# A change to a kernel

A Trainium2 kernel in raw Bass. Each change is traced through the code before it is run; then its result is given, and at the end why.

## The inputs

From the reference program:

~~~python
kernel_name = 'mk_perceiver_d1_seqx_r2_420c5b'
~~~

The reference program's inputs, by name, type and shape:

~~~text
x: float32 [8, 64, 512]
ctx_1024: float32 [8, 1601, 512]
L0_xattn_Wq: float32 [512, 512]
L0_xattn_Wk: float32 [512, 512]
L0_xattn_Wv: float32 [512, 512]
L0_xattn_gru_wih: float32 [1536, 512]
L0_xattn_gru_whh: float32 [1536, 512]
L0_xattn_gru_bih: float32 [1536]
L0_xattn_gru_bhh: float32 [1536]
L0_xattn_slot_norm_w: float32 [512]
L0_xattn_input_norm_w: float32 [512]
L0_attn_Wqkv: float32 [1536, 512]
L0_attn_bqkv: float32 [1536]
L0_attn_Wo: float32 [512, 512]
L0_attn_bo: float32 [512]
L0_ffn_router_w: float32 [512, 8]
L0_ffn_router_b: float32 [8]
L0_ffn_routed_w1: float32 [8, 512, 256]
L0_ffn_routed_w3: float32 [8, 512, 256]
L0_ffn_routed_w2: float32 [8, 256, 512]
L0_ffn_shared_w1: float32 [2, 512, 256]
L0_ffn_shared_w3: float32 [2, 512, 256]
L0_ffn_shared_w2: float32 [2, 256, 512]
~~~

## The kernel

This version passes the check below. Parts that the changes do not touch are left out, as marked.

~~~python
from contextlib import ExitStack
import concourse.bass as bass
from concourse import mybir
F32 = mybir.dt.float32
F16 = mybir.dt.float16
BF16 = mybir.dt.bfloat16
I32 = mybir.dt.int32
ALU = mybir.AluOpType
ACT = mybir.ActivationFunctionType
AX = mybir.AxisListType.X
P = 128
B, K, D, M = 8, 64, 512, 1601
DC = D // P
# ... lines 14 to 17 left out
ITERS = 3
# ... lines 19 to 21 left out
ROWS = B * K
RT = ROWS // P
WS = 128.0
# ... lines 25 to 29 left out
HD = D // HC
HG = HC // 4
NJ = 3 * HG
GB = 8
HEAD_SCALE = float(HD) ** -0.5
NE, NS = 8, 2
# ... lines 36 to 41 stand in the diff
    def __call__(self, ins):
        self.n += 1
        ins.then_inc(self.sem, 1)
        return self.n
    def after(self, n):
        self.eng.wait_ge(self.sem, self.base + n)
def rsqrt(dve, st, v, y, t):
    st.after(st(dve.tensor_scalar(y.bitcast(I32), v.bitcast(I32), -0.5, MAGIC, ALU.mult, ALU.add)))
    for _ in range(3):
# ... lines 51 to 53 left out
def root_seed(dve, st, v, y, ready):
    dve.tensor_scalar(y.bitcast(I32), v.bitcast(I32), -0.5, MAGIC, ALU.mult, ALU.add).then_inc(ready, 1)
# ... lines 56 to 74 left out
def normalise(dve, st, src, dst, mv, small, ready):
    var, rstd, tmp = (small[:, j] for j in range(3))
    st.after(st(dve.tensor_scalar(var, mv[:, :, 1], LN_EPS, None, ALU.add)))
    rsqrt(dve, st, var, rstd, tmp)
    for t in range(RT):
        dve.tensor_scalar(dst[:, t], src[:, t], mv[:, t, 0:1], rstd[:, t:t + 1], ALU.subtract,
                          ALU.mult).then_inc(ready, 1)
def split_passes(lhs, rhs):
    return [(lhs(0), rhs(0)), (lhs(0), rhs(1)), (lhs(1), rhs(0))]
def words(buf):
    return buf[:].rearrange("p c m -> p (c m)").bitcast(F32)
# ... lines 86 to 95 left out
def recurrence(nc, c, dram, slots, rows, big, e):
    cleared = []
    with ExitStack() as ctx:
        def sb(name, shape, dt=F32):
            return ctx.enter_context(nc.sbuf_tensor(name, shape, dt))
        def sem(name):
            cleared.append(nc.alloc_semaphore(name=name))
            return cleared[-1]
# ... lines 104 to 118 left out
        ctxT = big.ctxT
# ... lines 120 to 174 left out
        consts_done, picks, zeroed = sem("consts_done"), sem("picks"), sem("zeroed")
# ... lines 176 to 178 left out
        folded, folded_f32, folded_hi, folded_lo = (sem(n) for n in ("folded", "folded_f32", "folded_hi", "folded_lo"))
# ... lines 180 to 198 left out
        updated, u_split, gated = sems("updated"), sems("u_split"), sems("gated")
        rz_tanh, cand_sum, cand_tanh, h_new = sems("rz_tanh"), sems("cand_sum"), sems("cand_tanh"), sems("h_new")
        dve_done, pool_done = sem("s_dve_done"), sem("s_pool_done")
        NF = DC + DC * 3
        ROUNDS = ITERS * PAIRS + 1
# ... lines 204 to 225 left out
        block = ctx.enter_context(nc.Block())
        @block.sync
        def _(sp):
# ... lines 229 to 268 left out
            for g, (first, end, highs, lows) in enumerate(((0, 16, 9, 7), (16, 2 * GC, GC, GC))):
# ... lines 270 to 274 left out
                sp.dma_start_transpose(whhT[:, first:end].rearrange("p a c m -> p (a c) m"),
                                       whh_halves[:, first:end].rearrange("p s d -> p (s d)")).then_inc(whh_turned[g], 16)
            sp.wait_ge(folded, NF)
# ... lines 278 to 291 left out
            sp.dma_start(rows, dram.x.rearrange("b k d -> (b k) d").rearrange("(t p) d -> p t d", p=P)).then_inc(big.x_in, 16)
            for n in range(2):
                sp.wait_ge(stored[n], 16 * (PAIRS - 1))
            sp.dma_start(slots[:, 0:RT - 1].rearrange("p t c r -> p (t c r)"),
                         res_d[:, 0:RT - 1].rearrange("p t c n k -> p (t c n k)")).then_inc(big.res_in, 16)
            sp.wait_ge(scored[0], PAIRS * ITERS)
# ... lines 298 to 305 stand in the diff
                pool.dma_start(vec_rows[at:at + DC, :], src.rearrange("(c p) -> c p", p=P)).then_inc(vec_in, 16)
            pool.memset(c.ident32[:], 0.0).then_inc(consts_done, 1)
            pool.memset(c.ones32[:], 1.0).then_inc(consts_done, 1)
            pool.memset(bias_rows, 0.0).then_inc(zeroed, 1)
            pool.wait_ge(consts_done, 2)
            pool.affine_select(out=c.ident32[:], in_=c.ident32[:], compare_op=ALU.not_equal, fill=1.0,
                               base=0, pattern=[[-1, P]], channel_multiplier=1).then_inc(consts_done, 1)
            pool.memset(tail[:], 0.0).then_inc(zeroed, 1)
            pool.wait_ge(zeroed, 2)
            bih, bhh = (b.rearrange("(c p) -> c p", p=P) for b in (dram.gru_bih, dram.gru_bhh))
            for half in range(2):
                at = 32 * half
                for dst, src in ((0, bih[0:2 * DC]), (2 * DC, bhh[0:2 * DC]), (4 * DC, bhh[2 * DC:GC]), (5 * DC, bih[2 * DC:GC])):
                    pool.dma_start(bias_rows[at + dst:at + dst + src.shape[0], :], src).then_inc(bias_in, 16)
# ... lines 320 to 322 left out
            for part, (first, others) in enumerate(((0, (2 * DC, 32, 32 + 2 * DC)), (4 * DC, (32 + 4 * DC,)))):
                pool.tensor_copy(c.pick[:, part], one_of(first)).then_inc(picks, 1)
# ... lines 325 to 352 left out
        def _(act):
# ... lines 354 to 365 left out
            def turned_block(t):
                act.wait_ge(turned, t + 1)
                act.activation(wihT[:, 0, :, t * P:(t + 1) * P], turn_bank(t).rearrange("p (c g) -> p c g", c=DC), ACT.Copy,
                               scale=WS).then_inc(turned_hi, 1)
            def x_out(t):
# ... lines 371 to 729 left out
        def _(pe):
            def turn(t):
                if t % DC == 0:
                    pe.wait_ge(wih_in[t // DC], 16)
                if t >= 4:
                    pe.wait_ge(turned_lo, t - 3)
                for dc in range(DC):
                    mm = pe.transpose(turn_bank(t)[:, dc * P:(dc + 1) * P], wih_raw[:, t, dc * P:(dc + 1) * P], c.ident32[:])
                mm.then_inc(turned, 1)
# ... lines 739 to 782 left out
            def hidden(n, a, b):
                chunks([gate_cols(n, g) for g in range(a, b)],
                       lambda i, dc, o: whhT[:, (whh_lo_at if i else whh_hi_at)(a + o), dc], hs[n], False)
# ... lines 786 to 828 left out
            def one_round(r):
                both = r + 1 < ROUNDS
# ... lines 831 to 888 left out
    nc.clear_and_free_semaphores(cleared)
    nc.all_engine_barrier()
def wqkv_rows(big):
    return words(big.ctxT[0])[:, 0:NJ * D].rearrange("p (j d) -> p j d", j=NJ)
def load_wqkv(sp, dram, big):
    w_rows = dram.Wqkv.rearrange("(i ii s e) d -> ii s e i d", i=HG, ii=4, s=3)
# ... lines 895 to 901 stand in the diff
        def sem(name):
            return ctx.enter_context(nc.semaphore("p_" + name))
        bank = ctx.enter_context(nc.psum_tensor("p_bank", [P, 8, 512], F32))
        xn = slots.rearrange("p t c r -> p t (c r)")
        xT = sb("p_xT", [P, 2, DC, ROWS], F16)
        raw = wqkv_rows(big)
        wo_raw = sb("p_wo_raw", [P, DC, D])
        bias_rows = sb("p_bias_rows", [NJ, P])
        bias = sb("p_bias", [P, NJ])
# ... lines 911 to 916 stand in the diff
                "turned_hi", "turned_lo", "b_turned", "b_out", "projected", "proj_out", "moved", "dve_done"))
        def turned_dst(j, part):
            if j < NJ:
                return wT[:, part, :, j * P:(j + 1) * P]
            return woT[:, part, :, (j - NJ) * P:(j - NJ + 1) * P]
        b_rows = dram.bqkv.rearrange("(i ii s e) -> s i ii e", i=HG, ii=4, s=3)
        AHEAD = DC
        block = ctx.enter_context(nc.Block())
# ... lines 925 to 935 stand in the diff
                act.dma_start(bias_rows[HG * s:HG * s + HG, :].rearrange("i (ii e) -> i ii e", ii=4),
                              b_rows[s]).then_inc(b_in, 16)
            def turned_high(j):
                act.wait_ge(turned, j + 1)
                act.activation(turned_dst(j, 0), bank[:, 4 + j % 4, :].rearrange("p (c g) -> p c g", c=DC),
                               ACT.Copy, scale=WS).then_inc(turned_hi, 1)
            for j in range(AHEAD):
                turned_high(j)
            for t in range(RT):
                act.wait_ge(x_turned, t + 1)
                act.copy(xT[:, 0, :, t * P:(t + 1) * P], bank[:, t, :].rearrange("p (c r) -> p c r", c=DC)).then_inc(x_hi, 1)
            act.wait_ge(b_out, 1)
            for j in range(NJ):
                turned_high(j + AHEAD)
                act.wait_ge(projected, j + 1)
                act.activation(raw[:, j, :], bank[:, j % 4, :], ACT.Identity, bias=bias[:, j:j + 1],
                               scale=1.0 / WS).then_inc(proj_out, 1)
        @block.vector
        def _(dve):
            st = Steps(dve, dve_done)
            dve.wait_ge(big.x_in, 16)
# ... lines 957 to 961 left out
            def turned_low(j):
                dve.wait_ge(turned_hi, j + 1)
                dve.scalar_tensor_tensor(turned_dst(j, 1), bank[:, 4 + j % 4, :].rearrange("p (c g) -> p c g", c=DC),
                                         WS, turned_dst(j, 0), ALU.mult, ALU.subtract).then_inc(turned_lo, 1)
# ... lines 966 to 976 left out
        def _(pe):
# ... lines 978 to 983 left out
            def turn(j):
                if j >= 4:
                    pe.wait_ge(turned_lo, j - 3)
                if j == NJ:
                    pe.wait_ge(wo_in, 16)
                src = raw[:, j] if j < NJ else wo_raw[:, j - NJ]
                for dc in range(DC):
                    mm = pe.transpose(bank[:, 4 + j % 4, dc * P:(dc + 1) * P], src[:, dc * P:(dc + 1) * P], c.ident32[:])
                mm.then_inc(turned, 1)
# ... lines 993 to 1014 left out
def head_attention(nc, c, dram, slots, rows, folded, woT, big, ex):
    qT, kT, vT = folded
    with ExitStack() as ctx:
        def sb(name, shape, dt=F32):
            return ctx.enter_context(nc.sbuf_tensor(name, shape, dt))
        def sem(name):
            return ctx.enter_context(nc.semaphore("t_" + name))
# ... lines 1022 to 1024 left out
        yb = ctx.enter_context(nc.psum_tensor("t_y", [P, 512], F32))
# ... lines 1026 to 1044 left out
        block = ctx.enter_context(nc.Block())
        @block.sync
        def _(sp):
            for ii in range(4):
                sp.dma_start(vT[:, ii:HC:4, :], wqkv_rows(big)[32 * ii:32 * ii + 32, 2 * HG:3 * HG, :]).then_inc(v_moved, 16)
            sp.dma_start(bo_row[:], dram.bo.partition_broadcast(P)).then_inc(bo_in, 16)
            for t in range(RT):
                sp.wait_ge(vals_out, 4 * (t + 1))
                for ii in range(4):
                    sp.dma_start(valsT[32 * ii:32 * ii + 32, :, t * P:(t + 1) * P],
                                 vals[:, ii:HC:4, t * P:(t + 1) * P]).then_inc(moved[t], 16)
        @block.gpsimd
        def _(pool):
            pool.memset(prob, 0.0).then_inc(zeroed, 1)
# ... lines 1059 to 1169 left out
        def _(pe):
# ... lines 1171 to 1195 left out
            def values(k):
# ... lines 1197 to 1205 left out
            def project(t):
                pe.wait_ge(vals_lo, t + 1)
                if t >= 1:
                    pe.wait_ge(y_out, t)
# ... lines 1210 to 1214 left out
                mm.then_inc(y_done, 1)
            scores(0)
            scores(1)
            for k in range(B):
# ... lines 1219 to 1221 left out
                    scores(k + 2)
                if k >= 4 and k % 2 == 0:
                    project((k - 4) // 2)
# ... lines 1225 to 1237 stand in the diff
            return ctx.enter_context(nc.sbuf_tensor(name, shape, dt))
# ... lines 1239 to 1422 stand in the diff
                    mm = pe.transpose(yb[:, t, dc * P:(dc + 1) * P], xn[:, t, dc * P:(dc + 1) * P], c.ident32[:])
                mm.then_inc(x_turned, 1)
            pe.wait_ge(x_out, RT)
# ... lines 1426 to 1490 stand in the diff
                     Wqkv, bqkv, Wo, bo, router_w, router_b, routed_w1, routed_w3, routed_w2,
                     shared_w1, shared_w3, shared_w2, out):
    dram = Named()
    dram.x, dram.ctx, dram.Wq, dram.Wk, dram.Wv = x, ctx_1024, Wq, Wk, Wv
    dram.gru_wih, dram.gru_whh, dram.gru_bih, dram.gru_bhh = gru_wih, gru_whh, gru_bih, gru_bhh
    dram.slot_norm_w, dram.input_norm_w = slot_norm_w, input_norm_w
    dram.Wqkv, dram.bqkv, dram.Wo, dram.bo = Wqkv, bqkv, Wo, bo
    dram.router_w, dram.router_b = router_w, router_b
    dram.routed, dram.shared = (routed_w1, routed_w3, routed_w2), (shared_w1, shared_w3, shared_w2)
    with ExitStack() as ctx:
        def sb(name, shape, dt):
            return ctx.enter_context(nc.sbuf_tensor(name, shape, dt))
        def sem(name):
            return ctx.enter_context(nc.semaphore(name))
        c = Named()
        c.ident32, c.ones32 = sb("ident32", [P, P], F32), sb("ones32", [P, P], F32)
        c.bias16 = sb("bias16", [P, P], F16)
        c.pick = sb("pick", [P, 2, 2 * DC], F16)
        big = Named()
        big.ctxT = [sb(f"ctxT{n}", [P, HALVES * DC, P], F16) for n in range(2)]
        big.last = sb("unit2", [P, HALVES, D], F16)
        in_last = big.last[:].rearrange("p s d -> p (s d)").bitcast(F32)
        rows = in_last[:, 0:RT * D].rearrange("p (t d) -> p t d", t=RT)
        slots = in_last[:, RT * D:2 * RT * D].rearrange("p (t c r) -> p t c r", t=RT, c=DC)
        big.wqkv_in = sem("wqkv_in")
# ... lines 1516 to 1526 stand in the diff
            wqkvT = folded[2][:].rearrange("p c t -> p (c t)").bitcast(F16)[:, 0:2 * DC * G3]\
# ... lines 1528 to 1534 stand in the diff
        'L0_xattn_gru_bih', 'L0_xattn_gru_bhh', 'L0_xattn_slot_norm_w', 'L0_xattn_input_norm_w', 'L0_attn_Wqkv',
        'L0_attn_bqkv', 'L0_attn_Wo', 'L0_attn_bo', 'L0_ffn_router_w', 'L0_ffn_router_b', 'L0_ffn_routed_w1',
        'L0_ffn_routed_w3', 'L0_ffn_routed_w2', 'L0_ffn_shared_w1', 'L0_ffn_shared_w3', 'L0_ffn_shared_w2']
_OUTS = [((8, 64, 512), 'float32')]
def kernel(**inputs):
# ... lines 1540 to 1545 left out
    for name in _INS:
        a = _np.ascontiguousarray(inputs[name])
        arrays[f"in_{name}_dram"] = a
        args.append(nc.dram_tensor(f"in_{name}_dram", a.shape, _mybir.dt.from_np(a.dtype), kind="ExternalInput").ap())
    for i, (shape, dtype) in enumerate(_OUTS):
        dt = _mybir.dt.from_np(_np.dtype(dtype))
        args.append(nc.dram_tensor(f"out_{i}_dram", shape, dt, kind="ExternalOutput").ap())
    perceiver_kernel(nc, *args)
    r = _run(nc, [arrays], core_ids=[0])
    got = tuple(r.results[0][f"out_{i}_dram"] for i in range(len(_OUTS)))
    return got[0]
~~~

## The check

Each version is built for the chip and then run in the instruction-level simulator with its race detector on. The run must end, and the outputs must be finite and agree with the reference within bounds. A version can fail by a data race, a semaphore race, a deadlock, NaN or inf, wrong values, a read of memory that it has not written, or a refusal by the build. The simulator fills memory that was never written with NaN and refuses most reads of bytes that still belong to an earlier tile. The race detector takes semaphore waits and drains, with what follows from them, as order. Queue order serves between TensorE's matmuls and transposes, except in the row-tile case below; on another engine it does not order a compute instruction's write after an earlier compute instruction's read, whatever the distance. It also counts as data races, when nothing orders them, two engines on one PSUM bank and 32-partition quadrant, reads included; two matmuls from different row tiles of one tiling mode into one bank and quadrant; and two Pool instructions in which different Q7 cores both read or both write the same 16 partitions, the cores being counted from each operand's start partition. A wait on an engine's compute instruction covers its earlier compute instructions. Most reads of SBUF or PSUM bytes last written under another tensor's name are refused, padding included.

## Change 1, to the kernel above

~~~diff
--- before.py
+++ after.py
@@ -36,6 +36,8 @@
 HH = 2
 GS = 4.0
 MAGIC = 1597463007.0
+CHUNKS = DC + HH
+NB = (2 * ROWS) // P + NE - 1
 class Steps:
     def __init__(self, eng, sem):
         self.eng, self.sem, self.base, self.n = eng, sem, 0, 0
@@ -298,8 +300,7 @@
             load_wqkv(sp, dram, big)
             sp.wait_ge(scored[1], PAIRS * ITERS)
             for n in range(NS):
-                load_w13(sp, dram.shared, n, e, n)
-                load_w2(sp, dram.shared, n, e, n)
+                load_expert(sp, dram.shared, n, e.raw[n], e.shared_in[n])
         @block.gpsimd
         def _(pool):
             for at, src in ((0, dram.slot_norm_w), (DC, dram.input_norm_w)):
@@ -895,7 +896,7 @@
     for s in range(3):
         for ii in range(4):
             sp.dma_start(wqkv_rows(big)[32 * ii:32 * ii + 32, HG * s:HG * s + HG, :], w_rows[ii, s]).then_inc(big.wqkv_in, 16)
-def project_qkv(nc, c, dram, slots, rows, folded, wT, woT, big):
+def project_qkv(nc, c, dram, slots, rows, folded, wT, woT, big, e):
     with ExitStack() as ctx:
         def sb(name, shape, dt=F32):
             return ctx.enter_context(nc.sbuf_tensor(name, shape, dt))
@@ -911,6 +912,8 @@
         stats = sb("p_stats", [P, RT, 6])
         mv = sb("p_mv", [P, RT, 2])
         small = sb("p_small", [P, 3, RT])
+        nothing = sb("p_nothing", [P, 2 * D], F16)
+        cleared = sem("cleared")
         wo_in, b_in, h_rows, x_rows, xn_ready, x_turned, x_hi, x_lo, turned, turned_hi, turned_lo, \
             b_turned, b_out, projected, proj_out, moved, dve_done = (sem(n) for n in (
                 "wo_in", "b_in", "h_rows", "x_rows", "xn_ready", "x_turned", "x_hi", "x_lo", "turned",
@@ -925,11 +928,16 @@
         @block.sync
         def _(sp):
             sp.dma_start(wo_raw[:], dram.Wo.rearrange("(c p) d -> p c d", p=P)).then_inc(wo_in, 16)
+            sp.wait_ge(cleared, 1)
+            sp.dma_start(e.xg_d.rearrange("(b p) d -> p b d", p=P), nothing[:].unsqueeze(1).to_broadcast([P, NB, 2 * D])).then_inc(e.zeroed, 16)
             for s in range(2):
                 sp.wait_ge(proj_out, HG * (s + 1))
                 for ii in range(4):
                     sp.dma_start(folded[s][:, ii:HC:4, :], raw[32 * ii:32 * ii + 32, HG * s:HG * s + HG, :]).then_inc(moved, 16)
             sp.wait_ge(moved, 8 * 16)
+        @block.gpsimd
+        def _(pool):
+            pool.memset(nothing[:], 0.0).then_inc(cleared, 1)
         @block.scalar
         def _(act):
             for s in range(3):
@@ -1225,13 +1233,12 @@
                 values(k)
             project(RT - 2)
             project(RT - 1)
-def load_w13(eng, weights, ex, e, slot):
+def load_expert(eng, weights, ex, dst, landed):
     for j in range(2):
-        src = weights[j][bass.ds(ex, 1)].rearrange("a (c p) n -> (a p) c n", p=P)
-        eng.dma_start(e.raw[:, slot, j].rearrange("p (c n) -> p c n", c=src.shape[1]), src).then_inc(e.w13_in[slot], 16)
-def load_w2(eng, weights, ex, e, slot):
-    src = weights[2][bass.ds(ex, 1)].rearrange("a (c p) n -> (a p) c n", p=P)
-    eng.dma_start(e.raw[:, slot, 2].rearrange("p (c n) -> p c n", c=src.shape[1]), src).then_inc(e.w2_in[slot], 16)
+        eng.dma_start(dst[:, 0:DC * D].rearrange("p (c n) -> p c n", c=DC)[:, :, j * HH * P:(j + 1) * HH * P],
+                      weights[j][ex].rearrange("(c p) n -> p c n", p=P)).then_inc(landed, 16)
+    eng.dma_start(dst[:, DC * D:CHUNKS * D].rearrange("p (c n) -> p c n", c=HH),
+                  weights[2][ex].rearrange("(c p) n -> p c n", p=P)).then_inc(landed, 16)
 def experts(nc, c, dram, rows, out, e):
     with ExitStack() as ctx:
         def sb(name, shape, dt=F32):
@@ -1239,184 +1246,311 @@
         def sem(name):
             return ctx.enter_context(nc.semaphore("e_" + name))
         yb = ctx.enter_context(nc.psum_tensor("e_y", [P, RT, D], F32))
-        hid = ctx.enter_context(nc.psum_tensor("e_hid", [P, 2, HH, ROWS], F32))
-        xn = sb("e_xn", [P, RT, D])
-        xT = sb("e_xT", [P, DC, ROWS])
-        xs = sb("e_xs", [P, 2, DC, ROWS], F16)
+        hid = ctx.enter_context(nc.psum_tensor("e_hid", [P, 2, D], F32))
+        gTb = ctx.enter_context(nc.psum_tensor("e_gTb", [P, D], F32))
+        route = ctx.enter_context(nc.psum_tensor("e_route", [P, D], F32))
+        wall = sb("e_wall", [P, 2 * CHUNKS * NE + 3, D], F16)
+        ws = sb("e_ws", [P, NS, 2, CHUNKS, D], F16)
+        in_0, in_1, in_2 = e.free
+        xn, xT = (in_0[:, j * RT * D:(j + 1) * RT * D] for j in range(2))
+        xn, xT = xn.rearrange("p (t d) -> p t d", t=RT), xT.rearrange("p (c r) -> p c r", c=DC)
+        x16 = in_0[:, 2 * RT * D:3 * RT * D].bitcast(F16).rearrange("p (t i d) -> p t i d", t=RT, i=2)
+        shared_raw = e.raw
+        got = in_1[:, 0:2 * RT * D].rearrange("p (j t d) -> p j t d", j=2, t=RT)
+        ysb = in_1[:, 2 * RT * D:3 * RT * D].rearrange("p (b d) -> p b d", b=RT)
+        xs = in_2[:, 0:RT * D].bitcast(F16).rearrange("p (i c r) -> p i c r", i=2, c=DC)
+        xg = in_2[:, RT * D:2 * RT * D].bitcast(F16).rearrange("p (b c r) -> p b c r", b=4, c=2 * DC)
+        g32 = in_2[:, 2 * RT * D:2 * RT * D + 2 * HH * P].rearrange("p (b h) -> p b h", b=2)
+        th = in_0[:, 3 * RT * D:].rearrange("p (b h) -> p b h", b=2)
+        gs = in_1[:, 3 * RT * D:].bitcast(F16).rearrange("p (b i h r) -> p b i h r", b=2, i=2, h=HH)
         small = sb("e_small", [P, 3, RT])
         rw = sb("e_rw", [P, DC, NE])
         rb_row = sb("e_rb_row", [P, NE])
         rank = sb("e_rank", [P, NE])
-        lg = sb("e_lg", [P, RT, NE])
-        key = sb("e_key", [P, RT, NE])
-        pick1 = sb("e_pick1", [P, RT, NE])
-        pick2 = sb("e_pick2", [P, RT, NE])
-        rest = sb("e_rest", [P, RT, NE])
+        lg, key, rest, place, both = (sb("e_" + n, [P, RT, NE]) for n in ("lg", "key", "rest", "place", "both"))
+        pick = [sb(f"e_pick{j}", [P, RT, NE]) for j in range(2)]
         col = sb("e_col", [P, 4, RT])
-        gT = sb("e_gT", [NE, 2, ROWS], F16)
-        sel = sb("e_sel", [NE, NE, P], F16)
-        gate_row = sb("e_gate_row", [P, NE, ROWS])
-        raw = e.raw
-        ws = sb("e_ws", [P, 2, 2, 3, 1024], F16)
-        th = sb("e_th", [P, HH * ROWS])
-        gs = sb("e_gs", [P, 2, 2, HH, ROWS], F16)
-        x_ready, x_turned, x_out, x_hi, x_lo, r_in, routed, gexp_in, gexp_out, gates_out, g_turned, gT_hi, gT_lo, \
-            spread, spread_out, w13_hi, w13_lo, w2_hi, w2_lo, hid_done, tanhd, hid_read, g_f32, g_hi, g_lo, y_done, y_last, y_out, o_out, \
-            consts, dve_done = (sem(n) for n in (
-                "x_ready", "x_turned", "x_out", "x_hi", "x_lo", "r_in", "routed", "gexp_in", "gexp_out",
-                "gates_out", "g_turned", "gT_hi", "gT_lo", "spread", "spread_out", "w13_hi", "w13_lo", "w2_hi", "w2_lo", "hid_done", "tanhd",
-                "hid_read", "g_f32", "g_hi", "g_lo", "y_done", "y_last", "y_out", "o_out", "consts", "dve_done"))
-        def experts_in_turn(eng, base, body):
-            for n in range(NS):
-                body(n, 0, n % 2, n, False)
-            with eng.Fori(0, NE // 2 - 1) as i:
-                base(i)
-                for u in range(2):
-                    body(NS + 2 * i + u, i + 1, u, 2 * i + u, True)
-            base(NE // 2 - 1)
-            for u in range(2):
-                body(NS + NE - 2 + u, NE // 2, u, NE - 2 + u, True)
-        def left(n, ahead):
-            return not isinstance(n, int) or n + ahead < NS + NE
+        gates = sb("e_gates", [P, 2, RT])
+        earlier = sb("e_earlier", [P, P])
+        count = sb("e_count", [P, NE])
+        sums = [sb(f"e_sums{j}", [P, 2 * NE]) for j in range(2)]
+        where = sb("e_where", [P, 2, RT])
+        where_i = sb("e_where_i", [P, 2, RT], I32)
+        block_no = sb("e_block_no", [P, NB])
+        past = sb("e_past", [P, NB, NE])
+        owner = sb("e_owner", [P, NB])
+        owner_i = sb("e_owner_i", [P, NB], I32)
+        y_d = nc.dram_tensor("y_scratch", [NB * P, D], F32)
+        x_ready, x_turned, x_out, x_hi, x_lo, r_in, x16_hi, x16_lo, routed, consts, picked, counted, gexp_in, gexp_out, gates_out, \
+            placed, owned, scattered, ws_hi, ws_lo, wall_hi, wall_lo, hid_done, tanhd, g_done, g_turned, gs_hi, gs_lo, \
+            down_done, shared_out, y_copied, summed, o_out, dve_done = (sem(n) for n in (
+                "x_ready", "x_turned", "x_out", "x_hi", "x_lo", "r_in", "x16_hi", "x16_lo", "routed", "consts", "picked", "counted",
+                "gexp_in", "gexp_out", "gates_out", "placed", "owned", "scattered", "ws_hi", "ws_lo", "wall_hi", "wall_lo",
+                "hid_done", "tanhd", "g_done", "g_turned", "gs_hi", "gs_lo", "down_done", "shared_out", "y_copied", "summed", "o_out",
+                "dve_done"))
+        wall_in = [sem(f"wall_in{n}") for n in range(NE)]
+        xg_in = [sem(f"xg_in{s}") for s in range(4)]
+        y_stored = [sem(f"y_stored{s}") for s in range(RT)]
+        got_in = [sem(f"got_in{t}") for t in range(RT)]
+        NSB = NS * RT
+        NALL = NSB + NB
+        NW = NE * CHUNKS
+        def wall_raw(n):
+            return wall[:, 2 * n + 3:2 * n + 5].rearrange("p s d -> p (s d)").bitcast(F32)
+        def wall_half(reg, i, chunk):
+            span = wall[:, 3 * i:3 * i + 2 * NW].rearrange("p (n s) d -> p n s d", s=2 * CHUNKS)
+            return span[:, bass.ds(reg, 1), 2 * chunk].rearrange("p a d -> p (a d)")
+        def chunks_in(b):
+            return (min(CHUNKS * max(b - 1, 0), NW), min(CHUNKS * b, NW)) if b < NSB + 1 else (NW, NW)
         block = ctx.enter_context(nc.Block())
         @block.sync
         def _(sp):
             sp.dma_start(rw[:], dram.router_w.rearrange("(c p) n -> p c n", p=P)).then_inc(r_in, 16)
             sp.dma_start(rb_row[:], dram.router_b.partition_broadcast(P)).then_inc(r_in, 16)
-            with sp.Fori(0, NE // 2) as i:
-                for u in range(2):
-                    n = NS + 2 * i + u
-                    sp.wait_ge(w13_lo, n - 1)
-                    load_w13(sp, dram.routed, 2 * i + u, e, u)
-                    sp.wait_ge(w2_lo, n - 1)
-                    load_w2(sp, dram.routed, 2 * i + u, e, u)
+            for n in range(NE):
+                load_expert(sp, dram.routed, n, wall[:, 2 * CHUNKS * n + 3:2 * CHUNKS * (n + 1) + 3].rearrange("p s d -> p (s d)").bitcast(F32),
+                            wall_in[n])
+            sp.wait_ge(scattered, 2 * RT * 16)
+            for k in range(NB):
+                if k >= 4:
+                    sp.wait_ge(hid_done, NSB + k - 3)
+                sp.dma_start_transpose(xg[:, k % 4], e.xg_d[k * P:(k + 1) * P, :]).then_inc(xg_in[k % 4], 16)
             for t in range(RT):
-                sp.wait_ge(y_out, t + 1)
+                sp.wait_ge(summed, t + 1)
                 sp.dma_start(out.rearrange("b k d -> (b k) d")[t * P:(t + 1) * P, :], rows[:, t]).then_inc(o_out, 16)
             sp.wait_ge(o_out, 16 * RT)
         @block.gpsimd
         def _(pool):
             for n in range(NE):
                 pool.memset(rank[:, n:n + 1], float(NE - n)).then_inc(consts, 1)
+            for k in range(NB):
+                pool.memset(block_no[:, k:k + 1], float(k)).then_inc(consts, 1)
+            for j in range(2):
+                pool.memset(sums[j][:], 0.0).then_inc(consts, 1)
+            pool.affine_select(out=earlier[:], in_=c.ones32[:], compare_op=ALU.is_gt, fill=0.0,
+                               base=0, pattern=[[1, P]], channel_multiplier=-1).then_inc(consts, 1)
+            pool.wait_ge(e.zeroed, 16)
+            pool.wait_ge(x16_hi, 1)
+            pool.wait_ge(x16_lo, 1)
+            pool.wait_ge(placed, 1)
+            for t in range(RT):
+                for j in range(2):
+                    pool.indirect_dma_start(e.xg_d[:, :], bass.IndirectOffsetOnAxis(where_i[:, j, t:t + 1], axis=0),
+                                            x16[:, t].rearrange("p i d -> p (i d)"), None).then_inc(scattered, 16)
+            for s in range(RT):
+                pool.wait_ge(y_stored[s], 16 * len(range(s, NB, RT)))
+            pool.wait_ge(ws_lo, NS)
+            pool.wait_ge(ws_hi, NS)
+            for t in range(RT):
+                for j in range(2):
+                    pool.indirect_dma_start(got[:, j, t], None, y_d[:, :],
+                                            bass.IndirectOffsetOnAxis(where_i[:, j, t:t + 1], axis=0)).then_inc(got_in[t], 16)
         @block.scalar
         def _(act):
-            def high_w13(n, turn, slot):
-                act.wait_ge(e.w13_in[slot], (turn + 1) * 32)
-                if not isinstance(n, int) or n >= 2:
-                    act.wait_ge(hid_done, n - 1)
-                act.activation(ws[:, slot, 0, 0:2], raw[:, slot, 0:2], ACT.Copy, scale=WS).then_inc(w13_hi, 1)
-            def high_w2(n, turn, slot):
-                act.wait_ge(e.w2_in[slot], (turn + 1) * 16)
-                if not isinstance(n, int) or n >= 2:
-                    act.wait_ge(y_done, n - 1)
-                act.activation(ws[:, slot, 0, 2], raw[:, slot, 2], ACT.Copy, scale=WS).then_inc(w2_hi, 1)
-            high_w13(0, 0, 0)
-            high_w2(0, 0, 0)
+            def shared_high(s):
+                act.wait_ge(e.shared_in[s], 48)
+                act.activation(ws[:, s, 0].rearrange("p c d -> p (c d)"), shared_raw[s], ACT.Copy, scale=WS).then_inc(ws_hi, 1)
+            def wall_high(first, end):
+                for n in range(first, end):
+                    if n % CHUNKS == 0:
+                        act.wait_ge(wall_in[n // CHUNKS], 48)
+                    if n >= 2:
+                        act.wait_ge(wall_lo, n - 1)
+                    act.activation(wall[:, 2 * n], wall_raw(n), ACT.Copy, scale=WS).then_inc(wall_hi, 1)
+            def tanh_of(b):
+                act.wait_ge(hid_done, b + 1)
+                if b >= 2:
+                    act.wait_ge(g_done, b - 1)
+                act.activation(th[:, b % 2], hid[:, b % 2, 0:HH * P], ACT.Tanh, scale=0.5 / WS).then_inc(tanhd, 1)
+            def turned_high(b):
+                act.wait_ge(g_turned, b + 1)
+                if b >= 2:
+                    act.wait_ge(down_done, b - 1)
+                act.copy(gs[:, b % 2, 0], gTb[:, 0:HH * P].rearrange("p (h r) -> p h r", h=HH)).then_inc(gs_hi, 1)
+            def y_out(k):
+                act.wait_ge(down_done, NSB + k + 1)
+                if k == 0:
+                    act.wait_ge(ws_lo, NS)
+                if k >= RT:
+                    act.wait_ge(y_stored[k % RT], 16 * (k // RT))
+                act.activation(ysb[:, k % RT], yb[:, k % RT], ACT.Copy, scale=1.0 / (WS * GS)).then_inc(y_copied, 1)
+                act.wait_ge(y_copied, k + 1)
+                act.dma_start(y_d[k * P:(k + 1) * P, :], ysb[:, k % RT]).then_inc(y_stored[k % RT], 16)
+            shared_high(0)
             for t in range(RT):
                 act.wait_ge(x_turned, t + 1)
                 act.copy(xT[:, :, t * P:(t + 1) * P], yb[:, t, :].rearrange("p (c r) -> p c r", c=DC)).then_inc(x_out, 1)
             act.wait_ge(x_out, RT)
-            act.copy(xs[:, 0], xT[:]).then_inc(x_hi, 1)
-            high_w13(1, 0, 1)
-            act.wait_ge(gexp_in, 1)
-            act.activation(lg[:], lg[:], ACT.Exp).then_inc(gexp_out, 1)
-            def gates_spread(n):
-                act.wait_ge(spread, n + 1)
-                act.activation(gate_row[:, n], yb[:, (n + 2) % RT, :], ACT.Copy,
-                               scale=0.5 / (WS * WS)).then_inc(spread_out, 1)
-            def expert(n, turn, slot, ex, is_routed):
-                act.wait_ge(hid_done, n + 1)
-                if not isinstance(n, int) or n >= 1:
-                    act.wait_ge(g_lo, n)
-                act.activation(th[:], hid[:, 0].rearrange("p c t -> p (c t)"), ACT.Tanh, scale=0.5 / WS).then_inc(tanhd, 1)
-                if isinstance(n, int) and n == 0:
-                    act.wait_ge(g_turned, 1)
-                    act.activation(gT[:, 0], yb[0:NE, 1, :], ACT.Copy, scale=GS).then_inc(gT_hi, 1)
-                    for m in range(NE):
-                        gates_spread(m)
-                act.wait_ge(g_f32, n + 1)
-                act.copy(gs[:, slot, 0], th[:].rearrange("p (c t) -> p c t", c=HH)).then_inc(g_hi, 1)
-                if left(n, 1):
-                    high_w2(n + 1, turn + slot, 1 - slot)
-                if left(n, 2):
-                    high_w13(n + 2, turn + 1, slot)
-            experts_in_turn(act, lambda i: None, expert)
+            act.copy(xs[:, 0], xT).then_inc(x_hi, 1)
+            act.wait_ge(x_ready, RT)
+            act.copy(x16[:, :, 0], xn).then_inc(x16_hi, 1)
+            for b in range(NALL + 2):
+                if b == 1:
+                    shared_high(1)
+                if b == 2:
+                    act.wait_ge(gexp_in, 1)
+                    act.activation(col[:, 2], col[:, 2], ACT.Exp).then_inc(gexp_out, 1)
+                if b < NALL:
+                    tanh_of(b)
+                if 1 <= b <= NALL:
+                    turned_high(b - 1)
+                if b >= NSB + 2:
+                    y_out(b - NSB - 2)
+                wall_high(*chunks_in(b))
         @block.vector
         def _(dve):
             st = Steps(dve, dve_done)
-            normalise(dve, st, rows, xn, e.mv, small, x_ready)
-            def low_w13(n, slot):
-                dve.wait_ge(w13_hi, n + 1)
-                dve.scalar_tensor_tensor(ws[:, slot, 1, 0:2], raw[:, slot, 0:2], WS, ws[:, slot, 0, 0:2], ALU.mult,
-                                         ALU.subtract).then_inc(w13_lo, 1)
-            def low_w2(n, slot):
-                dve.wait_ge(w2_hi, n + 1)
-                dve.scalar_tensor_tensor(ws[:, slot, 1, 2], raw[:, slot, 2], WS, ws[:, slot, 0, 2], ALU.mult,
-                                         ALU.subtract).then_inc(w2_lo, 1)
-            low_w13(0, 0)
-            dve.wait_ge(x_hi, 1)
-            dve.tensor_tensor(xs[:, 1], xT[:], xs[:, 0], ALU.subtract).then_inc(x_lo, 1)
-            st(dve.tensor_copy(sel[:], c.ident32[0:NE, 0:NE].unsqueeze(2).to_broadcast([NE, NE, P])))
-            dve.wait_ge(r_in, 32)
-            dve.wait_ge(routed, 1)
-            dve.wait_ge(consts, NE)
+            def shared_low(s):
+                dve.wait_ge(ws_hi, s + 1)
+                dve.scalar_tensor_tensor(ws[:, s, 1].rearrange("p c d -> p (c d)"), shared_raw[s], WS, ws[:, s, 0].rearrange("p c d -> p (c d)"),
+                                         ALU.mult, ALU.subtract).then_inc(ws_lo, 1)
+            def wall_low(first, end):
+                for n in range(first, end):
+                    dve.wait_ge(wall_hi, n + 1)
+                    dve.scalar_tensor_tensor(wall[:, 2 * n + 3], wall_raw(n), WS, wall[:, 2 * n], ALU.mult, ALU.subtract).then_inc(wall_lo, 1)
+            def gated(b):
+                dve.wait_ge(tanhd, b + 1)
+                t = th[:, b % 2]
+                st.after(st(dve.scalar_tensor_tensor(t, t, 1.0, hid[:, b % 2, 0:HH * P], ALU.add, ALU.mult)))
+                if b >= 2:
+                    dve.wait_ge(g_turned, b - 1)
+                dve.scalar_tensor_tensor(g32[:, b % 2], t, 0.5 * GS / (WS * WS), hid[:, b % 2, HH * P:2 * HH * P], ALU.mult, ALU.mult)\
+                    .then_inc(g_done, 1)
+            def turned_low(b):
+                dve.wait_ge(gs_hi, b + 1)
+                dve.tensor_tensor(gs[:, b % 2, 1], gTb[:, 0:HH * P].rearrange("p (h r) -> p h r", h=HH), gs[:, b % 2, 0], ALU.subtract)\
+                    .then_inc(gs_lo, 1)
+            def shared_sum(t):
+                dve.wait_ge(down_done, RT * (NS - 1) + t + 1)
+                dve.scalar_tensor_tensor(rows[:, t], yb[:, t], 1.0 / (WS * GS), rows[:, t], ALU.mult, ALU.add).then_inc(shared_out, 1)
             def wide(a):
                 return a.unsqueeze(2).to_broadcast([P, RT, NE])
             ranks = rank[:].unsqueeze(1).to_broadcast([P, RT, NE])
-            st.after(st(dve.tensor_tensor(lg[:], yb[:, 0, 0:RT * NE].rearrange("p (t n) -> p t n", n=NE),
-                                          rb_row[:].unsqueeze(1).to_broadcast([P, RT, NE]), ALU.add)))
-            def first_largest(values, largest, pick):
+            def first_largest(values, largest, chosen):
                 st.after(st(dve.tensor_reduce(largest, values, AX, ALU.max)))
                 st.after(st(dve.tensor_tensor(key[:], values, wide(largest), ALU.is_equal)))
                 st.after(st(dve.tensor_tensor(key[:], key[:], ranks, ALU.mult)))
                 st.after(st(dve.tensor_reduce(col[:, 3], key[:], AX, ALU.max)))
-                st.after(st(dve.tensor_tensor(pick, key[:], wide(col[:, 3]), ALU.is_equal)))
-            first_largest(lg[:], col[:, 0], pick1[:])
-            st.after(st(dve.scalar_tensor_tensor(rest[:], pick1[:], -1e30, lg[:], ALU.mult, ALU.add)))
-            first_largest(rest[:], col[:, 1], pick2[:])
-            st.after(st(dve.tensor_tensor(pick1[:], pick1[:], pick2[:], ALU.add)))
-            dve.tensor_tensor(lg[:], lg[:], wide(col[:, 0]), ALU.subtract).then_inc(gexp_in, 1)
-            dve.wait_ge(gexp_out, 1)
-            st.after(st(dve.tensor_tensor(lg[:], lg[:], pick1[:], ALU.mult)))
-            st.after(st(dve.tensor_reduce(col[:, 2], lg[:], AX, ALU.add)))
-            st.after(st(dve.reciprocal(col[:, 2], col[:, 2])))
-            dve.tensor_tensor(lg[:], lg[:], wide(col[:, 2]), ALU.mult).then_inc(gates_out, 1)
-            low_w13(1, 1)
-            low_w2(0, 0)
-            before = st.n
-            def expert(n, turn, slot, ex, is_routed):
-                dve.wait_ge(tanhd, n + 1)
-                h1, h3 = (hid[:, j].rearrange("p c t -> p (c t)") for j in range(2))
-                st.after(st(dve.scalar_tensor_tensor(th[:], th[:], 1.0, h1, ALU.add, ALU.mult)))
-                if isinstance(n, int) and n == 0:
-                    dve.wait_ge(gT_hi, 1)
-                    dve.scalar_tensor_tensor(gT[:, 1], yb[0:NE, 1, :], GS, gT[:, 0], ALU.mult, ALU.subtract).then_inc(gT_lo, 1)
-                if is_routed:
-                    dve.tensor_tensor(th[:], th[:], h3, ALU.mult).then_inc(hid_read, 1)
-                    dve.wait_ge(hid_read, n + 1)
-                    gr = gate_row[:, bass.ds(ex, 1)].rearrange("p a t -> p (a t)").unsqueeze(1).to_broadcast([P, HH, ROWS])
-                    dve.tensor_tensor(th[:].rearrange("p (c t) -> p c t", c=HH), th[:].rearrange("p (c t) -> p c t", c=HH),
-                                      gr, ALU.mult).then_inc(g_f32, 1)
-                else:
-                    dve.scalar_tensor_tensor(th[:], th[:], 0.5 * GS / (WS * WS), h3, ALU.mult, ALU.mult).then_inc(hid_read, 1)
-                    dve.wait_ge(hid_read, n + 1)
-                    dve.nop().then_inc(g_f32, 1)
-                if left(n, 1):
-                    low_w2(n + 1, 1 - slot)
-                dve.wait_ge(g_hi, n + 1)
-                dve.tensor_tensor(gs[:, slot, 1], th[:].rearrange("p (c t) -> p c t", c=HH), gs[:, slot, 0],
-                                  ALU.subtract).then_inc(g_lo, 1)
-                if left(n, 2):
-                    low_w13(n + 2, slot)
-            def between(i):
-                st.base, st.n = before + NS + 2 * i, 0
-            experts_in_turn(dve, between, expert)
+                st.after(st(dve.tensor_tensor(chosen, key[:], wide(col[:, 3]), ALU.is_equal)))
+            def choose():
+                dve.wait_ge(r_in, 32)
+                dve.wait_ge(routed, 1)
+                dve.wait_ge(consts, NE + NB + 3)
+                st.after(st(dve.tensor_tensor(lg[:], route[:, 0:RT * NE].rearrange("p (t n) -> p t n", n=NE),
+                                              rb_row[:].unsqueeze(1).to_broadcast([P, RT, NE]), ALU.add)))
+                first_largest(lg[:], col[:, 0], pick[0][:])
+                st.after(st(dve.scalar_tensor_tensor(rest[:], pick[0][:], -1e30, lg[:], ALU.mult, ALU.add)))
+                first_largest(rest[:], col[:, 1], pick[1][:])
+                dve.tensor_tensor(both[:], pick[0][:], pick[1][:], ALU.add).then_inc(picked, 1)
+                dve.tensor_tensor(col[:, 2], col[:, 1], col[:, 0], ALU.subtract).then_inc(gexp_in, 1)
+            def weigh():
+                dve.wait_ge(gexp_out, 1)
+                st.after(st(dve.tensor_scalar(gates[:, 0], col[:, 2], 1.0, None, ALU.add)))
+                st.after(st(dve.reciprocal(gates[:, 0], gates[:, 0])))
+                st.after(st(dve.tensor_tensor(gates[:, 1], gates[:, 0], col[:, 2], ALU.mult)))
+            def find_places():
+                def right(a, back):
+                    return a[:, NE - back:2 * NE - back]
+                prefix = route[:, 2 * RT * NE:3 * RT * NE].rearrange("p (t n) -> p t n", n=NE)
+                total = route[:, 3 * RT * NE:3 * RT * NE + NE]
+                dve.wait_ge(counted, 1)
+                st.after(st(dve.tensor_scalar(count[:], total, 0.0, None, ALU.add)))
+                blocks = right(sums[0], 0)
+                st.after(st(dve.tensor_scalar(blocks, count[:], 0.5, None, ALU.is_gt)))
+                for i in range(1, RT):
+                    st.after(st(dve.scalar_tensor_tensor(blocks, count[:], i * P + 0.5, blocks, ALU.is_gt, ALU.add)))
+                for step, (src, dst) in enumerate(((0, 1), (1, 0), (0, 1))):
+                    st.after(st(dve.tensor_tensor(right(sums[dst], 0), right(sums[src], 0), right(sums[src], 1 << step), ALU.add)))
+                st.after(st(dve.scalar_tensor_tensor(place[:], right(sums[1], 1).unsqueeze(1).to_broadcast([P, RT, NE]), float(P), prefix,
+                                                     ALU.mult, ALU.add)))
+                for j in range(2):
+                    st.after(st(dve.tensor_tensor(key[:], pick[j][:], place[:], ALU.mult)))
+                    st.after(st(dve.tensor_reduce(where[:, j], key[:], AX, ALU.add)))
+                dve.tensor_copy(where_i[:], where[:]).then_inc(placed, 1)
+                st.after(st(dve.tensor_tensor(past[:], right(sums[1], 0).unsqueeze(1).to_broadcast([P, NB, NE]),
+                                              block_no[:].unsqueeze(2).to_broadcast([P, NB, NE]), ALU.is_le)))
+                st.after(st(dve.tensor_reduce(owner[:], past[:], AX, ALU.add)))
+                st.after(st(dve.tensor_scalar(owner[:], owner[:], NE - 1.0, None, ALU.min)))
+                dve.tensor_copy(owner_i[:], owner[:]).then_inc(owned, 1)
+            normalise(dve, st, rows, xn, e.mv, small, x_ready)
+            shared_low(0)
+            dve.wait_ge(x_hi, 1)
+            dve.tensor_tensor(xs[:, 1], xT, xs[:, 0], ALU.subtract).then_inc(x_lo, 1)
+            choose()
+            dve.wait_ge(x16_hi, 1)
+            dve.tensor_tensor(x16[:, :, 1], xn, x16[:, :, 0], ALU.subtract).then_inc(x16_lo, 1)
+            for b in range(NALL + 2):
+                if b == 2:
+                    find_places()
+                    shared_low(1)
+                if b == 4:
+                    weigh()
+                if b < NALL:
+                    gated(b)
+                if 1 <= b <= NALL:
+                    turned_low(b - 1)
+                if RT * (NS - 1) + 2 <= b < RT * NS + 2:
+                    shared_sum(b - 2 - RT * (NS - 1))
+                wall_low(*chunks_in(b))
             for t in range(RT):
-                dve.wait_ge(y_last, t + 1)
-                dve.scalar_tensor_tensor(rows[:, t], yb[:, t, :], 1.0 / (WS * GS), rows[:, t], ALU.mult,
-                                         ALU.add).then_inc(y_out, 1)
+                dve.wait_ge(got_in[t], 32)
+                dve.wait_ge(shared_out, t + 1)
+                st.after(st(dve.scalar_tensor_tensor(rows[:, t], got[:, 0, t], gates[:, 0, t:t + 1], rows[:, t], ALU.mult, ALU.add)))
+                dve.scalar_tensor_tensor(rows[:, t], got[:, 1, t], gates[:, 1, t:t + 1], rows[:, t], ALU.mult, ALU.add).then_inc(summed, 1)
         @block.tensor
         def _(pe):
+            owner_of = [None] * NB
+            def know(k):
+                if k < NB:
+                    if k == 0:
+                        pe.wait_ge(owned, 1)
+                    owner_of[k] = pe.value_load(owner_i[0:1, k:k + 1], min_val=0, max_val=NE - 1)
+            def up(b):
+                if b >= 2:
+                    pe.wait_ge(g_done, b - 1)
+                k, (s, t) = b - NSB, divmod(b, RT)
+                if k < 0:
+                    pe.wait_ge(ws_hi, s + 1)
+                    pe.wait_ge(ws_lo, s + 1)
+                else:
+                    if k == 0:
+                        pe.wait_ge(wall_hi, NW)
+                        pe.wait_ge(wall_lo, NW)
+                    pe.wait_ge(xg_in[k % 4], 16 * (k // 4 + 1))
+                n = 0
+                for dc in range(DC):
+                    def x_half(i):
+                        return xs[:, i, dc, t * P:(t + 1) * P] if k < 0 else xg[:, k % 4, DC * i + dc]
+                    def w_half(i):
+                        return ws[:, s, i, dc] if k < 0 else wall_half(owner_of[k], i, dc)
+                    for a, w in split_passes(x_half, w_half):
+                        mm = pe.matmul(hid[:, b % 2], a, w, start=(n == 0), stop=(n == 3 * DC - 1))
+                        n += 1
+                mm.then_inc(hid_done, 1)
+            def turn(b):
+                pe.wait_ge(g_done, b + 1)
+                if b >= 1:
+                    pe.wait_ge(gs_lo, b)
+                for h in range(HH):
+                    mm = pe.transpose(gTb[:, h * P:(h + 1) * P], g32[:, b % 2, h * P:(h + 1) * P], c.ident32[:])
+                mm.then_inc(g_turned, 1)
+            def down(b):
+                pe.wait_ge(gs_hi, b + 1)
+                pe.wait_ge(gs_lo, b + 1)
+                k, (s, t) = b - NSB, divmod(b, RT)
+                if 0 <= k < RT:
+                    pe.wait_ge(shared_out, k + 1)
+                if k >= RT:
+                    pe.wait_ge(y_copied, k - RT + 1)
+                n = 0
+                for h in range(HH):
+                    def w_half(i):
+                        return ws[:, s, i, DC + h] if k < 0 else wall_half(owner_of[k], i, DC + h)
+                    for a, w in split_passes(lambda i: gs[:, b % 2, i, h], w_half):
+                        mm = pe.matmul(yb[:, t if k < 0 else k % RT], a, w, start=(n == 0 and (s == 0 or k >= 0)), stop=(n == 3 * HH - 1),
+                                       skip_group_check=True)
+                        n += 1
+                mm.then_inc(down_done, 1)
             for t in range(RT):
                 pe.wait_ge(x_ready, t + 1)
                 for dc in range(DC):
@@ -1426,65 +1560,32 @@
             pe.wait_ge(r_in, 32)
             for t in range(RT):
                 for dc in range(DC):
-                    mm = pe.matmul(yb[:, 0, t * NE:(t + 1) * NE], xT[:, dc, t * P:(t + 1) * P], rw[:, dc],
+                    mm = pe.matmul(route[:, t * NE:(t + 1) * NE], xT[:, dc, t * P:(t + 1) * P], rw[:, dc],
                                    start=(dc == 0), stop=(dc == DC - 1))
             mm.then_inc(routed, 1)
-            def hidden(n, slot):
-                pe.wait_ge(w13_hi, n + 1)
-                pe.wait_ge(w13_lo, n + 1)
-                if not (isinstance(n, int) and n == 0):
-                    pe.wait_ge(hid_read, n)
-                for j in range(2):
-                    for hc in range(HH):
-                        k = 0
-                        for dc in range(DC):
-                            at = dc * HH * P + hc * P
-                            for a, b in split_passes(lambda i: ws[:, slot, i, j, at:at + P], lambda i: xs[:, i, dc, :]):
-                                mm = pe.matmul(hid[:, j, hc, :], a, b, start=(k == 0), stop=(k == 3 * DC - 1))
-                                k += 1
-                mm.then_inc(hid_done, 1)
-            def down(n, slot, first, last):
-                pe.wait_ge(w2_hi, n + 1)
-                pe.wait_ge(w2_lo, n + 1)
-                pe.wait_ge(g_hi, n + 1)
-                pe.wait_ge(g_lo, n + 1)
-                for t in range(RT):
-                    k = 0
-                    for hc in range(HH):
-                        for a, b in split_passes(lambda i: gs[:, slot, i, hc, t * P:(t + 1) * P],
-                                                 lambda i: ws[:, slot, i, 2, hc * D:(hc + 1) * D]):
-                            mm = pe.matmul(yb[:, t, :], a, b, start=(first and k == 0), stop=(last and k == 5),
-                                           skip_group_check=True)
-                            k += 1
-                    if last:
-                        mm.then_inc(y_last, 1)
-                if not last:
-                    mm.then_inc(y_done, 1)
             pe.wait_ge(x_hi, 1)
             pe.wait_ge(x_lo, 1)
-            hidden(0, 0)
-            pe.wait_ge(gates_out, 1)
-            for t in range(RT):
-                mm = pe.transpose(yb[0:NE, 1, t * P:(t + 1) * P], lg[:, t], c.ident32[:])
-            mm.then_inc(g_turned, 1)
-            pe.wait_ge(gT_lo, 1)
-            def spread_gates(n):
-                if n >= RT:
-                    pe.wait_ge(spread_out, n - RT + 1)
-                for i in range(2):
-                    mm = pe.matmul(yb[:, (n + 2) % RT, :], sel[:, n, :], gT[:, i], start=(i == 0), stop=(i == 1))
-                mm.then_inc(spread, 1)
-            for n in range(NE):
-                spread_gates(n)
-            hidden(1, 1)
-            pe.wait_ge(spread_out, NE)
-            down(0, 0, True, False)
-            with pe.Fori(0, NE // 2) as i:
-                for u in range(2):
-                    n = NS + 2 * i + u
-                    hidden(n, u)
-                    down(n - 1, (u + 1) % 2, False, False)
-            down(NS + NE - 1, 1, False, True)
+            for b in range(NALL + 2):
+                if b < NALL:
+                    up(b)
+                if b == 1:
+                    pe.wait_ge(picked, 1)
+                    at = 2 * RT * NE
+                    pe.matmul(route[:, at:at + RT * NE], earlier[:], both[:].rearrange("p t n -> p (t n)"), start=True, stop=True,
+                              skip_group_check=True)
+                    for t in range(RT - 1):
+                        pe.matmul(route[:, at + (t + 1) * NE:at + RT * NE], c.ones32[:],
+                                  both[:, t].unsqueeze(1).to_broadcast([P, RT - 1 - t, NE]), start=False, stop=True, skip_group_check=True)
+                    for t in range(RT):
+                        mm = pe.matmul(route[:, at + RT * NE:at + (RT + 1) * NE], c.ones32[:], both[:, t], start=False, stop=True,
+                                       skip_group_check=True)
+                    mm.then_inc(counted, 1)
+                if 1 <= b <= NALL:
+                    turn(b - 1)
+                if b >= 2:
+                    down(b - 2)
+                if b >= NSB - 2:
+                    know(b - NSB + 2)
 class Named:
     pass
 def perceiver_kernel(nc, x, ctx_1024, Wq, Wk, Wv, gru_wih, gru_whh, gru_bih, gru_bhh, slot_norm_w, input_norm_w,
@@ -1516,11 +1617,13 @@
         big.x_in = sem("x_again_in")
         big.res_in = sem("res_in")
         e = Named()
-        e.raw = words(big.ctxT[1])[:, 0:6 * 1024].rearrange("p (s j n) -> p s j n", s=2, j=3)
+        e.free = (words(big.ctxT[0]), words(big.ctxT[1]), in_last[:, RT * D:])
+        e.raw = [e.free[1][:, n * CHUNKS * D:(n + 1) * CHUNKS * D] for n in range(NS)]
+        e.xg_d = nc.dram_tensor("xg_scratch", [NB * P, 2 * D], F16)
+        e.zeroed = sem("e_zeroed")
         e.stats = sb("e_stats", [P, RT, 6], F32)
         e.mv = sb("e_mv", [P, RT, 2], F32)
-        e.w13_in = [sem(f"w13_in{slot}") for slot in range(2)]
-        e.w2_in = [sem(f"w2_in{slot}") for slot in range(2)]
+        e.shared_in = [sem(f"shared_in{n}") for n in range(NS)]
         recurrence(nc, c, dram, slots, rows, big, e)
         with ExitStack() as inner:
             folded = [inner.enter_context(nc.sbuf_tensor(name, [P, HC, ROWS], F32)) for name in ("qT", "kT", "vT")]
@@ -1528,7 +1631,7 @@
                 .rearrange("p (s c g) -> p s c g", s=2, c=DC)
             folded = [f[0:HD] for f in folded]
             woT = inner.enter_context(nc.sbuf_tensor("woT", [P, 2, DC, D], F16))
-            project_qkv(nc, c, dram, slots, rows, folded, wqkvT, woT, big)
+            project_qkv(nc, c, dram, slots, rows, folded, wqkvT, woT, big, e)
             head_attention(nc, c, dram, slots, rows, folded, woT, big, e)
         experts(nc, c, dram, rows, out, e)
 _INS = ['x', 'ctx_1024', 'L0_xattn_Wq', 'L0_xattn_Wk', 'L0_xattn_Wv', 'L0_xattn_gru_wih', 'L0_xattn_gru_whh',
~~~

### Trace

1. The hunks, in the diff's order.
 - Constants: `CHUNKS = DC + HH` and `NB = (2 * ROWS) // P + NE - 1`.
 - Recurrence tail: `load_expert` into `e.raw[n]`, on `e.shared_in[n]`.
 - `project_qkv`: new `nothing` and `cleared`, a Pool memset, and a DMA zeroing DRAM `e.xg_d` on `e.zeroed`.
 - `load_expert` replaces `load_w13` and `load_w2`.
 - `experts`: token-major blocks, gather and scatter through DRAM, resident weights `wall`, new PSUM `hid`, `gTb`, `route`, and new loops on all five engines.
 - `perceiver_kernel`: `e.free`, `e.raw`, `e.xg_d`, `e.zeroed`, `e.shared_in`.

2. Numbers. B=8 and K=64 give ROWS=512 and RT=4. D=512 gives DC=4, and HH=2 gives CHUNKS=6. NE=8 and NS=2 give NB=8+7=15, NSB=8, NALL=23, NW=48.

3. Views. The line that sets HALVES is left out. The shape of `th[:, b % 2]` needs `in_0` to hold 3*2048+512=6656 words, so HALVES*512 halfwords means 26, which fits M=1601 in 13 tiles of two halves. Then `in_2` has 6656-2048=4608 words, and its views end at 2*2048+512=4608. `gs` takes 512 words as 1024 halfwords, 2*2*2*128. These agree.

4. Space. PSUM: `yb` 4 banks, `hid` 2, `gTb` 1, `route` 1, so all 8 are used. SBUF per partition, held from outside: 512+512+256+32+53248+26624+96+32=81312. `wall` is 99*1024=101376 and `ws` is 24576. The small tensors, rounded to 32 bytes, come to about 2656. The sum is 209920, under the about 208 KiB that the Trainium skill's SBUF page gives as usable. It fits with about 3 KiB to spare.

5. Does the in-place split of `wall` destroy data? Chunk n's raw words lie in slots 2n+3 and 2n+4; the high part goes to slot 2n and the low part to 2n+3. High n overwrites the second raw slot of chunk n-2, and `act.wait_ge(wall_lo, n - 1)` covers that chunk. The low write trails its own read, 2 bytes per 4 read. Slot 1 is neither written nor read. `wall_half` lands on 12*expert+2*chunk, plus 3 for the low half, which is right.

6. Zeroing DMA. `nothing` is memset and `sp.wait_ge(cleared, 1)` orders the read. Is the end of that read ordered before `head_attention` reuses the bytes? The block ends with `sp.wait_ge(moved, 8 * 16)` and nothing there waits on `e.zeroed`; Pool waits on it only in `experts`. The DMA page of the Trainium skill says completion is not FIFO per issuing engine. The tensors of `head_attention` are left out, so whether they cover those bytes is unseen. This stays a possible race.

7. Routing. `consts` gets 8+15+2+1=26, matching `NE + NB + 3`. Prefix columns are 64:96 and totals 96:104 in `route`. The `start=True` matmul clears the whole bank's bits, so the totals' first matmul overwrites. PE waits `picked` before writing that bank, after DVE's read of the logits. The scan of `sums` with shifts 1, 2, 4 ends in `sums[1]`, and `right(sums[1], 1)` is the exclusive sum. At most 15 blocks arise, so rows are unique and in range.

8. First trips. PE b=0: `up(0)` needs `ws_hi` and `ws_lo` at 1, given by `shared_high(0)` and `shared_low(0)`. ACT b=0 runs `tanh_of(0)` on `hid_done` 1. DVE runs `choose()` before its loop, so PE b=1 gets `picked` and returns `counted` before `turn(0)`. DVE b=2 takes `counted` in `find_places`, and `shared_low(1)` follows ACT's `shared_high(1)` of b=1. These trips advance.

9. Middle trip, b=5. `up(5)` needs `g_done` 4 (DVE b=3) and `ws_lo` 2. ACT does `tanh_of(5)`, `turned_high(4)`, then `wall_high(24, 30)`. DVE does `gated(5)`, `turned_low(4)`, then `wall_low(24, 30)`. Each wait is met by an earlier trip or by PE's same trip, so the loop still moves.

10. First routed trip, b=8. When are the last weight chunks split? `chunks_in(b)` returns `(min(CHUNKS * max(b - 1, 0), NW), min(CHUNKS * b, NW))` for b<9. b=0 gives (0,0), b=1 gives (0,6), b=7 gives (36,42), b=8 gives (42,48). After trip 7 `wall_hi` and `wall_lo` therefore stand at 42.

11. PE at b=8 calls `up(8)` first. There k = 8-8 = 0, so it executes `pe.wait_ge(wall_hi, NW)` and `pe.wait_ge(wall_lo, NW)`, that is 48 each, before any matmul. `hid_done` stands at 8 and reaches 9 only by `mm.then_inc(hid_done, 1)` at the end of this `up(8)`.

12. ACT at b=8 runs `tanh_of(8)` first, since 8 < 23, and it begins `act.wait_ge(hid_done, b + 1)`, that is 9. `wall_high(42, 48)` is the last statement of the same trip. DVE at b=8 is likewise in `gated(8)`, `dve.wait_ge(tanhd, b + 1)`, with `wall_low(42, 48)` behind it. Could another place raise `wall_hi`? `then_inc(wall_hi, 1)` appears only in `wall_high`, called only at the trip's end. PE waits for ACT's chunks 42 to 47, while ACT waits for PE's block 8. Nothing breaks the cycle, whatever the timing.

13. Remaining places, briefly. `ysb` and `got` overlay `shared_raw`; ACT waits `ws_lo` at k==0 and Pool waits both counts. `y_stored` thresholds are 64, 64, 64, 48, matching 4, 4, 4 and 3 stores. Reuse of `xg` is closed by `hid_done` NSB+k-3. These later trips are never completed.

14. Weighing. The cycle at b=8 is certain on every schedule: PE at `wall_hi` 48, ACT at `hid_done` 9, DVE at `tanhd` 9. The unwaited read of `nothing` would come earlier in the run, but it depends on unseen addresses and on how the detector treats later DMAs of the same queue. The forecast is a deadlock.

Verdict before the run: it deadlocks (chance of passing: 3 in 100).

### Result

The version deadlocked.

~~~text
DeadlockException: Deadlock detected!
simulate(): machine quiescent with 6 timeline(s) still parked — deadlock:
  Core 0: ACT waits for PE, PE waits for ACT.
  Core 0: ACT is stuck at I-21237 (EventSemaphore, just before kernel.py:1364): e_hid_done (Sem171) is 8 and must be >= 9. PE I-22130 (Matmult, kernel.py:1527) would add 1, but comes 20 instructions after I-22070, where PE is stuck; 14 more instructions would add to it.
  Core 0: PE is stuck at I-22070 (EventSemaphore, just before kernel.py:1527): e_wall_hi (Sem169) is 42 and must be >= 48. ACT I-21244 (Activation, kernel.py:1359) would add 1, but comes 5 instructions after I-21237, where ACT is stuck; 5 more instructions would add to it.
  Core 0: DVE is stuck at I-21662 (TensorScalarPtr, kernel.py:1414): e_tanhd (Sem172) is 8 and must be >= 9. ACT I-21238 (Activation, kernel.py:1364) would add 1, but comes 1 instruction after I-21237, where ACT is stuck; 14 more instructions would add to it.
  Core 0: SP is stuck at I-20970 (DmaTransposeAnt, kernel.py:1317): e_hid_done (Sem171) is 8 and must be >= 9. PE I-22130 (Matmult, kernel.py:1527) would add 1, but comes 20 instructions after I-22070, where PE is stuck; 14 more instructions would add to it.
  Core 0: PL is stuck at I-21059 (EventSemaphore, just after kernel.py:1338): e_y_stored0 (Sem195) is 0 and must be >= 64. ACT I-21271 (DMACopy, kernel.py:1378) would add 16, but comes 21 instructions after I-21237, where ACT is stuck; 3 more instructions would add to it.
~~~

## Trying a fix

Steps 10 to 12 found this fault: `e_wall_hi` is 42 of 48 for PE, `e_hid_done` 8 of 9 for ACT, `e_tanhd` 8 of 9 for DVE. `chunks_in` must finish all 48 chunks by trip 7, so its range starts one trip earlier, keeping PE's wait.

~~~diff
--- before.py
+++ after.py
@@ -1302,5 +1302,5 @@
             return span[:, bass.ds(reg, 1), 2 * chunk].rearrange("p a d -> p (a d)")
         def chunks_in(b):
-            return (min(CHUNKS * max(b - 1, 0), NW), min(CHUNKS * b, NW)) if b < NSB + 1 else (NW, NW)
+            return min(CHUNKS * b, NW), min(CHUNKS * (b + 1), NW)
         block = ctx.enter_context(nc.Block())
         @block.sync
~~~

Trips 0 to 7 now split six chunks each, so both wall counts reach 48 before `up(8)`. In trip 0 ACT needs `wall_lo` from DVE, which follows `choose()` and `gated(0)`; neither needs a later ACT statement. No space is added. The later trips run for the first time. The read of `nothing` has no wait of its own, but the later `moved` transfers likely cover it by ring order, so it remains the main risk. Chance of passing: 80 in 100.

The patched version passed the check.

The run confirms that the cycle is gone and that trips 8 to 24 complete; nothing was run on a chip. The patch cures the fault and adds no wait. It gives up one trip of slack for `wall_in`. "Must finish" by trip 7 is too strong: calling `wall_high` and `wall_low` ahead of `tanh_of` and `gated` would also serve. "No wait of its own" holds in `project_qkv`, but `experts` has `pool.wait_ge(e.zeroed, 16)`. Ring-order cover for `nothing` stays unproven.

## Why change 1 failed

The rule that decides the case follows from the code: an engine never passes a wait if every increment it still needs stands, in another engine's program, behind a wait that can be met only after the first wait has passed. Before the change `high_w13(n + 2, turn + 1, slot)` prepared weights two experts ahead, and `hidden` waited only for its own expert's count. The hang guide of the Trainium skill lists unsatisfiable semaphore waits as a cause of hangs, so a chip would hang too; not run.

The trace in hindsight. The forecast was right, and steps 10 to 12 decided it. Step 9 is false in "Each wait is met by an earlier trip or by PE's same trip": `gated(5)` waits `tanhd` 6, raised by ACT's `tanh_of(5)` of the same trip, and `wall_low(24, 30)` waits on ACT's same-trip `wall_hi`. The trip still advances. Step 6's read of `nothing` rested on left-out tensors of `head_attention`. It also passed over ring order: within one queue of one DMA engine a later write comes after an earlier read, so the full wait on `moved` covers the read where both transfers use the same rings. The patched version keeps those lines and its check reported no race, which settles nothing about a chip. That the build accepted the kernel agrees with the fit of step 4.

To carry over. When weight preparation is spread over the trips of a software pipeline, compute the count reached before the first consuming trip, and check that no share which that trip needs stands, in a producer's program, behind a wait that can be met only after that trip has passed its own wait for the share. A wait on the consumer's earlier trips is harmless: in the patched version `wall_high(42, 48)` stands behind the wait for `hid_done` 8, which `up(7)` meets.
